# A change to a kernel

A Trainium2 kernel in raw Bass. Each change is traced through the code before it is run; then its result is given, and at the end why.

## The inputs

The reference program's inputs, by name, type and shape:

~~~text
x: float32 [32, 64, 128]
ctx_1024: float32 [32, 64, 128]
mask_BxS2_bk0: bool [32, 64]
L0_attn_in_proj_w: float32 [128, 512]
L0_attn_conv_w: float32 [256, 1, 3]
L0_attn_conv_b: float32 [256]
L0_attn_x_proj_w: float32 [256, 288]
L0_attn_dt_proj_w: float32 [256, 256]
L0_attn_dt_proj_b: float32 [256]
L0_attn_out_proj_w: float32 [256, 128]
L0_attn_A_log: float32 [256, 16]
L0_attn_D_param: float32 [256]
L0_xattn_Wq: float32 [128, 1024]
L0_xattn_Wkv: float32 [128, 2048]
L0_xattn_Wo: float32 [1024, 128]
L0_xattn_bo: float32 [128]
L0_ffn_gate_w: float32 [128, 8]
L0_ffn_gate_up_w: float32 [8, 128, 512]
L0_ffn_down_w: float32 [8, 256, 128]
L1_attn_Wqkv: float32 [128, 384]
L1_attn_bqkv: float32 [384]
L1_attn_Wproj: float32 [128, 128]
L1_attn_bproj: float32 [128]
L1_xattn_Wq: float32 [128, 128]
L1_xattn_bq: float32 [128]
L1_xattn_Wk: float32 [128, 128]
L1_xattn_bk: float32 [128]
L1_xattn_Wv: float32 [128, 128]
L1_xattn_bv: float32 [128]
L1_xattn_Wo: float32 [128, 128]
L1_xattn_bo: float32 [128]
L1_ffn_Wr: float32 [128, 8]
L1_ffn_br: float32 [8]
L1_ffn_W1: float32 [8, 128, 512]
L1_ffn_b1: float32 [8, 512]
L1_ffn_W2: float32 [8, 512, 128]
L1_ffn_b2: float32 [8, 128]
~~~

## The kernel

This version passes the check below. Parts that the changes do not touch are left out, as marked.

~~~python
from contextlib import ExitStack
import numpy as np
import concourse.bass as bass
from concourse import mybir
F32 = mybir.dt.float32
BF16 = mybir.dt.bfloat16
U8 = mybir.dt.uint8
U32 = mybir.dt.uint32
ALU = mybir.AluOpType
ACT = mybir.ActivationFunctionType
AX = mybir.AxisListType
P = 128
BATCH, S, D = 32, 64, 128
GB = 8
NG = BATCH // GB
T = GB * S
NP = T // P
TH = T // 2
GH, NH = GB // 2, NP // 2
HEADS = 16
# ... lines 21 to 24 left out
E = 8
# ... lines 26 to 36 left out
K_SIN = K_COS + S
K_HEAD = K_SIN + S
# ... lines 39 to 41 left out
K_ALL = K_HALF + NP
# ... lines 43 to 61 left out
        self.sem, self.per_group = sem, per_group
    def at(self, g, k):
        return g * self.per_group + k
def wait_alone(eng, ready, sem, value):
    value = eng.to_reg(value)
    eng.wait_ge(ready.sem, 1)
    eng.wait_ge(sem, value)
MAMBA_LINKS = 11
LAYER_LINKS = 44
def build(nc, a, out):
    with ExitStack() as ctx:
        def sb(name, shape, dt=F32):
            return ctx.enter_context(nc.sbuf_tensor(name, shape, dt))
        def signal(name, per_group=1):
            return Signal(ctx.enter_context(nc.semaphore(name)), per_group)
        ctx.enter_context(nc.allow_non_contiguous_dma(reason="per-feature vectors"))
        kc = sb("kc", [P, K_ALL])
# ... lines 79 to 94 left out
        w_r0 = sb("w_r0", [P, E])
# ... lines 96 to 104 left out
        w_qkvx = sb("w_qkvx", [P, 3 * D])
# ... lines 106 to 109 left out
        w_r1 = sb("w_r1", [P, E])
# ... lines 111 to 127 left out
        ctxT = sb("ctxT", [P, T])
        bias0 = sb("bias0", [P, T])
        q1, kT1 = sb("q1", [P, T]), bias0
# ... lines 131 to 145 left out
        gateT = sb("gateT", [P, P])
# ... lines 147 to 154 left out
        Kx = [view(8 * x, 8, "p (b h j) -> p b h j", b=GH, h=HEADS) for x in range(2)]
# ... lines 156 to 162 left out
        ps = ctx.enter_context(nc.psum_tensor("ps", [P, 8, 512], F32))
# ... lines 164 to 168 left out
        setup, a_exp, zeros_set, swapped_set = signal("setup"), signal("a_exp"), signal("zeros_set"), signal("swapped_set")
        var_ready, rstd_ready, xn_ready, xnT_done, xT_ready = (
# ... lines 171 to 173 left out
        x_kept, x_mixed = signal("x_kept"), signal("x_mixed")
# ... lines 175 to 180 left out
        bu_done, scan_done, hc_done, y_added = (signal(n, NC * N) for n in ("bu_done", "scan_done", "hc_done", "y_added"))
        yg_ready, mamba_done = signal("yg_ready"), signal("mamba_done")
        q0_done, q0_top, q0_bottom, k0_done, k0_ready = (signal(n, HP) for n in ("q0_done", "q0_top", "q0_bottom", "k0_done", "k0_ready"))
        v0_done, v0_ready, qd_zero = signal("v0_done", NP), signal("v0_ready", NP), signal("qd_zero", 2)
        s_done, s_read, exp_done, pT_done, pT_ready, o_done = (
            signal(n, 3 * NP) for n in ("s_done", "s_read", "exp_done", "pT_done", "pT_ready", "o_done"))
        shifted0, sum_ready, normed, o0_ready = (signal(n, NP) for n in ("shifted0", "sum_ready", "normed", "o0_ready"))
        max_ready, shifted1, o1_ready, o1T_done = (
            signal(n, 2 * NP) for n in ("max_ready", "shifted1", "o1_ready", "o1T_done"))
        o1T_ready = signal("o1T_ready", 2)
# ... lines 191 to 197 stand in the diff
        up_done, h1_act, h1_dve = signal("up_done", C1 * E), signal("h1_act", C1 * E // 2), signal("h1_dve", C1 * E // 2)
        down_done, acc_done = signal("down_done", 2 * E), signal("acc_done", 2 * E)
        gateT_done, gateT_ready, b2_done, b2_added = (signal(n) for n in ("gateT_done", "gateT_ready", "b2_done", "b2_added"))
        mamba_chain, layer_chain = signal("mamba_chain", MAMBA_LINKS), signal("layer_chain", LAYER_LINKS)
        block = ctx.enter_context(nc.Block())
        @block.sync
        def _(sp):
            def load(group, dst, src):
                sp.dma_start(dst, src).then_inc(weights[group].sem, 16)
# ... lines 207 to 211 left out
            def load_x(g):
                sp.dma_start(x_in[:], pairs_of(a["x"], g)).then_inc(x_loaded.sem, 16)
            def load_ctx(g):
                sp.dma_start(ctx_in[:], pairs_of(a["ctx_1024"], g)).then_inc(ctx_loaded.sem, 16)
            def load_mask(g):
                src = a["mask_BxS2_bk0"].rearrange("b s -> (b s)")[bass.ds(g * T, T)]
                sp.dma_start(mask_in[:], src.partition_broadcast(P)).then_inc(mask_loaded.sem, 16)
            def store_x(g):
                sp.wait_ge(acc_done.sem, acc_done.at(g, 2 * E))
                sp.dma_start(pairs_of(out, g), x_res[:]).then_inc(x_stored.sem, 16)
                sp.wait_ge(x_stored.sem, x_stored.at(g, 16))
                sp.nop().then_inc(out_free.sem, 1)
            sp.nop().then_inc(out_free.sem, 1)
# ... lines 225 to 263 left out
            load("moe1", w_r1[:], a["L1_ffn_Wr"])
# ... lines 265 to 267 left out
            load("moe1", w_2[:], a["L1_ffn_W2"].rearrange("e (c p) n -> p e c n", p=P))
# ... lines 269 to 283 stand in the diff
            def mm(out_ap, lhsT, rhs, start=True, stop=True):
                return pe.matmul(out_ap, lhsT, rhs, start=start, stop=stop)
            def turn_norm(g, l):
                i, bank = min(l, 1), 6 if l == 1 else 4
                pe.wait_ge(xn_ready[i].sem, xn_ready[i].at(g, max(l, 1)))
                for t in range(NP):
                    ins = pe.transpose(ps[:, bank, t * P:(t + 1) * P], xn[i][:, t, :], ident)
                ins.then_inc(xnT_done[i].sem, 1)
            def in_proj(g):
                pe.wait_ge(xT_ready[0].sem, xT_ready[0].at(g, 1))
# ... lines 294 to 311 left out
            def spread_bc(g, n, ring):
# ... lines 313 to 316 left out
                mm(ps[:, c_bank, :], sel[:, N + n:N + n + 1].to_broadcast([96, P]), bc_split[:]).then_inc(bc_spread.sem, 1)
# ... lines 318 to 339 left out
            def queries0(g, x):
                if x == 0:
                    pe.wait_ge(xT_ready[1].sem, xT_ready[1].at(g, 1))
# ... lines 343 to 351 left out
            def values0(g, p):
                q = 2 * (p % 2)
                if p < 2:
                    pe.wait_ge(q0_top.sem, q0_top.at(g, q + 2))
                    pe.wait_ge(q0_bottom.sem, q0_bottom.at(g, q + 2))
                else:
                    pe.wait_ge(k0_ready.sem, k0_ready.at(g, 4 + q + 2))
                for half in range(2):
                    cols = w_kv0[:, HP * P + half * 512:HP * P + (half + 1) * 512]
                    ins = mm(ps[:, q + half, :], ctxT[:, p * P:(p + 1) * P], cols)
                ins.then_inc(v0_done.sem, 1)
            def scores_of(g, k, p):
                if k == 0:
                    pe.wait_ge(v0_ready.sem, v0_ready.at(g, p + 1))
                    pe.wait_ge(q0_top.sem, q0_top.at(g, 4 * (p // 2 + 1)))
                    pe.wait_ge(q0_bottom.sem, q0_bottom.at(g, 4 * (p // 2 + 1)))
# ... lines 368 to 376 stand in the diff
                        pe.wait_ge(s_read.sem, s_read.at(g, k * NP + p - 1))
                bank = 2 * (p % 2)
                s_ps = ps[:, bank:bank + 2, :].rearrange("p k f -> p (k f)")
                for s2 in range(2):
                    b = 2 * (p % 2) + s2
                    if k == 0:
                        for h in range(HP):
                            at = (2 * h + s2) * S
                            ins = mm(s_ps[:, at:at + S], Qd[:, h, b, :], KT[:, p // 2, h, b * S:(b + 1) * S])
                    else:
                        for x in range(2):
                            ins = mm(ps[s2 * S:(s2 + 1) * S, bank + x, :], q1[:, (2 * p + s2) * S:(2 * p + s2 + 1) * S],
                                     Kx[p // 2][:, b, x * HP:(x + 1) * HP, :].rearrange("p h j -> p (h j)"))
                ins.then_inc(s_done.sem, 1)
            def turn_probs(g, k, p):
# ... lines 392 to 397 stand in the diff
                    pe.wait_ge(pT_ready.sem, pT_ready.at(g, k * NP + p))
# ... lines 399 to 424 left out
            def attention0(g, nxt):
# ... lines 426 to 434 left out
                scores_of(g, 0, 1)
# ... lines 436 to 442 left out
                    pe.wait_ge(z_ready.sem, z_ready.at(nxt, 2))
# ... lines 444 to 453 stand in the diff
                turn_probs(g, 0, 2)
                weigh_values0(g, 2)
# ... lines 456 to 459 left out
            def project1(g):
                turn_norm(g, 3)
                pe.wait_ge(xT_ready[1].sem, xT_ready[1].at(g, 3))
# ... lines 463 to 465 left out
                values1(xT, w_qkv1)
            def values1(src, w):
                w_v = w[:, 2 * D:].rearrange("p (h e d) -> p e h d", e=2, d=HD)
                for b in range(GB):
                    for e in range(2):
                        ins = mm(ps[e * S:(e + 1) * S, 5, b * S:(b + 1) * S], src[:, b * S:(b + 1) * S], w_v[:, e])
                ins.then_inc(v1_done.sem, 1)
            def keys_x(g):
# ... lines 474 to 486 stand in the diff
                    for s2 in range(2):
# ... lines 488 to 501 left out
            def attention1(g, k, w_p, nxt):
                for p in range(3):
                    scores_of(g, k, p)
                turn_probs(g, k, 0)
                scores_of(g, k, 3)
                turn_probs(g, k, 1)
# ... lines 508 to 530 stand in the diff
            def down(g, m, e, chunks, w):
# ... lines 532 to 542 left out
                for t in range(NP):
                    for c in range(chunks):
# ... lines 545 to 550 stand in the diff
                        if k >= 2:
                            pe.wait_ge(gated_done.sem, gated_done.at(g, k - 1))
                            pe.wait_ge(up_copied.sem, up_copied.at(g, k - 1))
# ... lines 554 to 564 stand in the diff
                        if k >= 4:
# ... lines 566 to 583 stand in the diff
            def group(g, nxt):
                pe.wait_ge(weights["attn0"].sem, need["attn0"])
                attention0(g, nxt)
# ... lines 587 to 593 stand in the diff
                if nxt is not None:
                    spread_bc(nxt, STEP_AT_NORM[3], 1)
# ... lines 596 to 598 left out
                if nxt is not None:
                    spread_bc(nxt, STEP_AT_NORM[4], 1)
                queries_x(g)
                attention1(g, 2, w_px, nxt)
# ... lines 603 to 609 stand in the diff
            in_proj(0)
# ... lines 611 to 617 left out
            with pe.Fori(0, NG - 1) as g:
# ... lines 619 to 621 left out
        def _(act):
            def copy_norm(g, l):
                i, bank = min(l, 1), 6 if l == 1 else 4
                act.wait_ge(xnT_done[i].sem, xnT_done[i].at(g, max(l, 1)))
                act.copy((xT0, xT)[i][:], ps[:, bank, :]).then_inc(xT_ready[i].sem, 1)
# ... lines 627 to 637 left out
            def copy_d(g):
                for c in range(NC):
                    act.wait_ge(xproj_done.sem, xproj_done.at(g, c + 1))
                    act.copy(d_raw[:, c, :], ps[:, 4 + c, :]).then_inc(draw_ready.sem, 1)
# ... lines 642 to 650 left out
            def decays(g, n):
                if n == 0:
                    act.wait_ge(delta_ready.sem, delta_ready.at(g, 1))
                for c in range(NC):
                    k = NC * n + c
                    if k >= 3:
                        act.wait_ge(scan_done.sem, scan_done.at(g, k - 2))
                    act.activation(decay[:, k % 3, :], delta[:, c, :], ACT.Exp,
                                   scale=a_neg[:, c, n:n + 1]).then_inc(decay_ready.sem, 1)
            def copy_ctx(g):
                act.wait_ge(ctxT_done.sem, ctxT_done.at(g, 1))
                act.copy(ctxT[:], ps[:, 7, :]).then_inc(ctxT_ready.sem, 1)
            def copy_keys0(g, x, units):
                for u in units:
                    act.wait_ge(k0_done.sem, k0_done.at(g, 4 * x + u + 1))
                    act.copy(KT[:, x, 2 * u:2 * u + 2, :].rearrange("p h t -> p (h t)"), ps[:, u, :]).then_inc(k0_ready.sem, 1)
# ... lines 667 to 672 left out
            def copy_values0(g, p):
                act.wait_ge(v0_done.sem, v0_done.at(g, p + 1))
                q = 2 * (p % 2)
                act.copy(V0[:, p % 2, :], ps[:, q:q + 2, :].rearrange("p k f -> p (k f)")).then_inc(v0_ready.sem, 1)
            def exps(g, k, p):
                if k == 0:
                    act.wait_ge(shifted0.sem, shifted0.at(g, p + 1))
                else:
                    act.wait_ge(shifted1.sem, shifted1.at(g, (k - 1) * NP + p + 1))
                act.activation(scores[:, p % 3, :], scores[:, p % 3, :], ACT.Exp).then_inc(exp_done.sem, 1)
            def copy_probs(g, k, p):
                bank = probs_bank(k, p)
                act.wait_ge(pT_done.sem, pT_done.at(g, k * NP + p + 1))
                if p >= 2:
                    act.wait_ge(o_done.sem, o_done.at(g, k * NP + p - 1))
                act.copy(probsT[:, p % 2].rearrange("p h q -> p (h q)"),
                         ps[:, bank:bank + 2, :].rearrange("p k f -> p (k f)")).then_inc(pT_ready.sem, 1)
            def copy_outputs0(g, p):
                act.wait_ge(o_done.sem, o_done.at(g, p + 1))
                at = (p % 2) * P
                act.copy(KT[:, p // 2, :, at:at + P].rearrange("p h (s i) -> p s h i", s=2),
                         ps[:, 6:8, :].rearrange("p s (h i) -> p s h i", h=HP)).then_inc(o0_ready.sem, 1)
            def attention0(g, nxt):
# ... lines 696 to 706 left out
                exps(g, 0, 1)
# ... lines 708 to 710 left out
                copy_probs(g, 0, 0)
                if nxt is not None:
                    softplus_log(nxt)
# ... lines 714 to 735 stand in the diff
            def copy_o1(g, k):
                act.wait_ge(o1T_done.sem, o1T_done.at(g, k * NP))
                act.copy(O1T[:], ps[:, 4, :]).then_inc(o1T_ready.sem, 1)
            def attention1(g, k, nxt):
                if nxt is not None:
                    decays(nxt, STEP_AT_NORM[2 + k])
                copy_norm(g, 2 + k)
                if k == 1:
                    expand(g, 1, 0)
                    expand(g, 1, 1)
# ... lines 746 to 748 left out
                exps(g, k, 0)
                copy_probs(g, k, 0)
# ... lines 751 to 775 stand in the diff
                        act.wait_ge(gu_done.sem, gu_done.at(g, k + 1))
                        if k >= 2:
# ... lines 778 to 789 stand in the diff
                        act.wait_ge(up_done.sem, up_done.at(g, k + 1))
# ... lines 791 to 805 stand in the diff
            copy_norm(0, 0)
# ... lines 807 to 810 left out
            for n in range(N):
                decays(0, n)
            copy_ctx(0)
            with act.Fori(0, NG - 1) as g:
# ... lines 815 to 817 left out
        def _(pool):
            def root(g, l):
                i = min(l, 1)
                pool.wait_ge(var_ready[i].sem, var_ready[i].at(g, max(l, 1)))
                pool.tensor_tensor(rstd[i][:], var_eps[i][:], kc[:, K_HALF:K_ALL], ALU.pow).then_inc(rstd_ready[i].sem, 1)
            def keep_x(g, last):
                if last is not None:
                    pool.wait_ge(x_mixed.sem, x_mixed.at(last, 1))
                    wait_alone(pool, zeros_set, x_loaded.sem, x_loaded.at(g, 16))
                else:
                    pool.wait_ge(x_loaded.sem, x_loaded.at(g, 16))
                pool.tensor_copy(x_keep[:], x_in[:]).then_inc(x_kept.sem, 1)
            def add_bias(g, l, x, bias):
                pool.wait_ge(xn_ready[1].sem, xn_ready[1].at(g, l))
                pool.tensor_tensor(x[:], x[:], bias[:].unsqueeze(1).to_broadcast([P, NP, D]), ALU.add).then_inc(biased.sem, 1)
# ... lines 833 to 839 left out
            def normalise(g, p):
                pool.wait_ge(sum_ready.sem, sum_ready.at(g, p + 1))
                v = scores[:, p % 3, :].rearrange("p (r j) -> p r j", j=S)
                pool.tensor_tensor(v, v, row_sum[:, p % 3, :].unsqueeze(2).to_broadcast([P, 2 * HP, S]), ALU.mult).then_inc(normed.sem, 1)
            def shift(g, k, p):
# ... lines 845 to 850 stand in the diff
                pool.memset(Qd[0:S, :, :, S:P], 0.0).then_inc(qd_zero.sem, 1)
                if last is None:
                    pool.wait_ge(qd_zero.sem, qd_zero.at(g, 1))
                else:
                    wait_alone(pool, zeros_set, qd_zero.sem, qd_zero.at(g, 1))
                pool.memset(Qd[S:P, :, :, 0:S], 0.0).then_inc(qd_zero.sem, 1)
                pool.wait_ge(qd_zero.sem, qd_zero.at(g, 2))
            def experts0(g, nxt):
                for e in range(E):
                    for c in range(C0):
# ... lines 861 to 863 left out
                        if e >= 2 and c == 0:
# ... lines 865 to 871 stand in the diff
                add_bias(g, 1, x_mix, bo0)
# ... lines 873 to 878 left out
                if nxt is not None:
                    add_y(nxt, STEP_AT_NORM[2])
                experts0(g, nxt)
                for k, name, bias in ((1, "attn1", bo1), (2, "attnx", box)):
                    root(g, 2 + k)
                    pool.wait_ge(weights[name].sem, need[name])
# ... lines 885 to 897 stand in the diff
            pool.memset(gate[:], 0.0)
            pool.memset(V1[:], 0.0).then_inc(zeros_set.sem, 1)
            for e in range(2):
                pool.wait_ge(zeros_set.sem, 1 + e)
                pool.memset(V1[e * S:(e + 1) * S, :, :, e, HD:], 1.0).then_inc(zeros_set.sem, 1)
            pool.wait_ge(zeros_set.sem, 3)
# ... lines 904 to 914 left out
        def _(dve):
# ... lines 916 to 924 left out
            def norm(g, l):
                src = (x_in, x_mix)[l] if l < 2 else x_res
                chain = mamba_chain if l < 2 else layer_chain
                i = min(l, 1)
                if l == 0:
                    dve.wait_ge(x_loaded.sem, x_loaded.at(g, 16))
                for t in range(NP):
                    ins = dve.bn_stats(stats[i][:, t, :], src[:, t, :])
                link_alone(chain, g, ins)
                for t in range(NP):
                    ins = dve.bn_aggr(mean_var[i][:, t, :], stats[i][:, t, :])
                link(chain, g, ins)
                dve.tensor_scalar(var_eps[i][:], mean_var[i][:, :, 1], LN_EPS, None, ALU.add).then_inc(var_ready[i].sem, 1)
                dve.wait_ge(rstd_ready[i].sem, rstd_ready[i].at(g, max(l, 1)))
                for t in range(NP):
                    ins = dve.tensor_scalar(xn[i][:, t, :], src[:, t, :], mean_var[i][:, t, 0:1], rstd[i][:, t:t + 1], ALU.subtract, ALU.mult)
                ins.then_inc(xn_ready[i].sem, 1)
            def conv(g):
                for c in range(NC):
# ... lines 944 to 947 left out
                    dve.scalar_tensor_tensor(u[:, :, 0:S - 1], raw[:, :, 1:S], w_conv[:, c, 2:3], u[:, :, 0:S - 1],
                                             ALU.mult, ALU.add).then_inc(conv_done.sem, 1)
# ... lines 950 to 956 left out
            def minus_abs(g):
                dve.wait_ge(z_ready.sem, z_ready.at(g, 2))
                dve.scalar_tensor_tensor(dt_e[:], dt_z[:], -1.0, dt_z[:], ALU.mult, ALU.min).then_inc(nz_ready.sem, 1)
# ... lines 960 to 966 left out
            def scan_step(g, n, ring):
                b_bank, c_bank = bc_banks(n, ring)
                dve.wait_ge(bc_spread.sem, bc_spread.at(g, n + 1))
                for c in range(NC):
# ... lines 971 to 973 left out
                    dve.tensor_tensor(state[:, k % 3, :], du[:, c, :], ps[:, b_bank, :], ALU.mult).then_inc(bu_done.sem, 1)
                for c in range(NC):
# ... lines 976 to 978 left out
                    dve.tensor_tensor_scan(state[:, k % 3, :], decay[:, k % 3, :], state[:, k % 3, :], 0.0, ALU.mult, ALU.add).then_inc(scan_done.sem, 1)
                for c in range(NC):
                    k = NC * n + c
                    dve.wait_ge(scan_done.sem, scan_done.at(g, k + 1))
                    dve.tensor_tensor(state[:, k % 3, :], state[:, k % 3, :], ps[:, c_bank, :], ALU.mult).then_inc(hc_done.sem, 1)
            def gate_y(g):
                dve.wait_ge(y_added.sem, y_added.at(g, NC * N))
                dve.wait_ge(gate_ready.sem, gate_ready.at(g, 2))
                dve.tensor_tensor(y_sum[:], y_sum[:], gate_act[:], ALU.mult).then_inc(yg_ready.sem, 1)
            def mix_x(g):
                dve.wait_ge(mamba_done.sem, mamba_done.at(g, 1))
                dve.wait_ge(x_kept.sem, x_kept.at(g, 1))
                dve.tensor_tensor(x_mix.rearrange("p t d -> p (t d)"), x_keep.rearrange("p t d -> p (t d)"), ps[:, 6, :],
                                  ALU.add).then_inc(x_mixed.sem, 1)
                dve.wait_ge(x_mixed.sem, x_mixed.at(g, 1))
            def softmax_front(g, k, p):
                dve.wait_ge(s_done.sem, s_done.at(g, k * NP + p + 1))
# ... lines 996 to 1021 left out
            def bottom_queries0(g, x):
                dve.wait_ge(qd_zero.sem, qd_zero.at(g, 2))
                for u in range(4):
                    dve.wait_ge(q0_done.sem, q0_done.at(g, 4 * x + u + 1))
                    dve.tensor_scalar(Qd[S:P, 2 * u:2 * u + 2, :, S:P], ps[S:P, u, :].rearrange("p (h b i) -> p h b i", h=2, b=GH), 0.125, None,
                                      ALU.mult).then_inc(q0_bottom.sem, 1)
            def mask_bias(g):
                dve.wait_ge(mask_loaded.sem, mask_loaded.at(g, 16))
                dve.tensor_scalar(bias0[:], mask_in[:], -NEG, NEG, ALU.mult, ALU.add).then_inc(mask_free.sem, 1)
# ... lines 1031 to 1057 left out
            def rotate(g, c):
# ... lines 1059 to 1061 left out
                for swapped, table, b in ((0, cos, b_qk1), (1, sin, b_sw1)):
                    dve.wait_ge(qk1_done.sem, qk1_done.at(g, 2 * (1 - c) + swapped + 1))
                    ins = dve.scalar_tensor_tensor(part[:, swapped, :].rearrange("p (b i) -> p b i", b=GB),
                                                   ps[:, 2 * c + swapped, :].rearrange("p (b i) -> p b i", b=GB),
                                                   b[:, c:c + 1], table, ALU.add, ALU.mult)
                link(layer_chain, g, ins)
                dst, ready = (q1, q1_rot) if c == 0 else (kT1, k1_rot)
                dve.tensor_tensor(dst[:], part[:, 0, :], part[:, 1, :], ALU.add).then_inc(ready.sem, 1)
            def add_value_bias(g, k):
                dve.wait_ge(v1_done.sem, v1_done.at(g, k))
                for e in range(2):
                    r = slice(e * S, (e + 1) * S)
# ... lines 1074 to 1087 stand in the diff
                dve.wait_ge(o_done.sem, o_done.at(g, k * NP + p + 1))
                o_ps = ps[:, 6 + p % 2, 0:HEADS * (HD + 1)].rearrange("p (h f) -> p h f", h=HEADS)
                link(layer_chain, g, dve.reciprocal(row_sum[:, p % 3, :], o_ps[:, :, HD]))
                dve.tensor_tensor(O1[:, p % 2].rearrange("p (h d) -> p h d", h=HEADS), o_ps[:, :, 0:HD],
                                  row_sum[:, p % 3, :].unsqueeze(2).to_broadcast([P, HEADS, HD]), ALU.mult).then_inc(o1_ready.sem, 1)
            def attention1(g, k, nxt):
                norm(g, 2 + k)
                if nxt is not None:
# ... lines 1096 to 1117 stand in the diff
                link(layer_chain, g, dve.tensor_tensor(x_flat, x_flat, ps[:, 0, :], ALU.add))
            def routing(g, m):
# ... lines 1120 to 1123 left out
                else:
                    link_alone(layer_chain, g, dve.tensor_tensor(logits[:], ps_l, br1[:].unsqueeze(1).to_broadcast([P, NP, E]), ALU.add))
# ... lines 1126 to 1142 left out
            def accumulate(g, m, e):
# ... lines 1144 to 1148 left out
                for t in range(NP):
                    ins = dve.scalar_tensor_tensor(x_res[:, t, :], ps[:, 4 + e % 2, t * P:(t + 1) * P], gate[:, t, e:e + 1],
                                                   x_res[:, t, :], ALU.mult, ALU.add)
                ins.then_inc(acc_done.sem, 1)
            def experts0(g, nxt):
                for e in range(E + 1):
                    for c in range(C0 if e < E else 0):
                        k = e * C0 + c
# ... lines 1157 to 1163 stand in the diff
                dve.wait_ge(acc_done.sem, acc_done.at(g, E))
            def experts1(g, nxt):
                for e in range(E + 1):
                    for c in range(1, C1 if e < E else 0, 2):
                        k = e * C1 + c
                        dve.wait_ge(up_done.sem, up_done.at(g, k + 1))
                        if e >= 2 and c == 1:
# ... lines 1171 to 1204 stand in the diff
            dve.wait_ge(a_exp.sem, 1)
            dve.tensor_scalar(a_neg[:], a_neg[:], -1.0, None, ALU.mult)
            dve.tensor_copy(sel[:], kc[0:96, K_SEL:K_IOTA]).then_inc(setup.sem, 1)
            dve.wait_ge(setup.sem, 1)
            norm(0, 0)
# ... lines 1210 to 1225 left out
            with dve.Fori(0, NG - 1) as g:
                group(g, g + 1)
            group(NG - 1, None)
def probs_bank(k, p):
    return 4 if k == 0 or p < 2 else 2 * (p % 2)
# ... lines 1231 to 1237 stand in the diff
    return x.rearrange("(b s) i d -> (s i) b d", s=2)[:, bass.ds(g * NP, NP), :]
# ... lines 1239 to 1256 left out
~~~

## The check

Each version is built for the chip and then run in the instruction-level simulator with its race detector on. The run must end, and the outputs must be finite and agree with the reference within bounds. A version can fail by a data race, a semaphore race, a deadlock, NaN or inf, wrong values, a read of memory that it has not written, or a refusal by the build. The simulator fills memory that was never written with NaN and refuses most reads of bytes that still belong to an earlier tile. The race detector takes semaphore waits and drains, with what follows from them, as order. Queue order serves between TensorE's matmuls and transposes, except in the row-tile case below; on another engine it does not order a compute instruction's write after an earlier compute instruction's read, whatever the distance. It also counts as data races, when nothing orders them, two engines on one PSUM bank and 32-partition quadrant, reads included; two matmuls from different row tiles of one tiling mode into one bank and quadrant; and two Pool instructions in which different Q7 cores both read or both write the same 16 partitions, the cores being counted from each operand's start partition. A wait on an engine's compute instruction covers its earlier compute instructions. Most reads of SBUF or PSUM bytes last written under another tensor's name are refused, padding included.

## Change 1, to the kernel above

~~~diff
--- before.py
+++ after.py
@@ -191,7 +191,8 @@
         attn_done = signal("attn_done", 3)
         qk1_done, v1_done = signal("qk1_done", 6), signal("v1_done", 2)
         q1_rot, q1_lin, k1_rot, k1_lin = signal("q1_rot"), signal("q1_lin"), signal("k1_rot"), signal("k1_lin")
-        v1_ready, kx_dve, kx_act = signal("v1_ready", 2), signal("kx_dve", 4), signal("kx_act", 4)
+        v1_ready = signal("v1_ready", 2)
+        kx_dve, kx_act, kx_pool = signal("kx_dve", 2), signal("kx_act", 4), signal("kx_pool", 4)
         route_done, top_ready, tope_ready, gate_w = signal("route_done", 2), signal("top_ready", 2), signal("tope_ready", 2), signal("gate_w", 2)
         gu_done, tanh_done, up_copied, gated_done, h0_done = (
             signal(n, C0 * E) for n in ("gu_done", "tanh_done", "up_copied", "gated_done", "h0_done"))
@@ -269,15 +270,22 @@
             sp.wait_ge(zeros_set.sem, 1)
             for t in range(NP):
                 load("moe1", b_2[32 * t:32 * t + E, t, :], a["L1_ffn_b2"])
-            with sp.Fori(0, NG - 1) as g:
-                sp.wait_ge(x_kept.sem, x_kept.at(g, 1))
-                sp.wait_ge(xn_ready[0].sem, xn_ready[0].at(g, 1))
-                load_x(g + 1)
+            def load_next(g):
                 sp.wait_ge(ctxT_done.sem, ctxT_done.at(g, 1))
                 load_ctx(g + 1)
                 wait_alone(sp, zeros_set, mask_free.sem, mask_free.at(g, 1))
                 load_mask(g + 1)
+            def load_x_after(g):
+                wait_alone(sp, zeros_set, x_kept.sem, x_kept.at(g, 1))
+                wait_alone(sp, zeros_set, xn_ready[0].sem, xn_ready[0].at(g, 1))
+                load_x(g + 1)
+            load_x_after(0)
+            with sp.Fori(0, NG - 2) as g:
+                load_next(g)
+                load_x_after(g + 1)
                 store_x(g)
+            load_next(NG - 2)
+            store_x(NG - 2)
             store_x(NG - 1)
         @block.tensor
         def _(pe):
@@ -368,9 +376,10 @@
                     pe.wait_ge(k0_ready.sem, k0_ready.at(g, 4 * (p // 2 + 1)))
                 else:
                     if p % 2 == 0:
-                        pe.wait_ge(kx_dve.sem, kx_dve.at(g, 2 * (k - 1) + p // 2 + 1))
+                        pe.wait_ge(kx_pool.sem, kx_pool.at(g, 2 * (k - 1) + p // 2 + 1))
                         pe.wait_ge(kx_act.sem, kx_act.at(g, 2 * (k - 1) + p // 2 + 1))
                     if p == 0:
+                        pe.wait_ge(kx_dve.sem, kx_dve.at(g, k))
                         q1_ready = q1_rot if k == 1 else q1_lin
                         pe.wait_ge(q1_ready.sem, q1_ready.at(g, 1))
                     if p >= 2:
@@ -392,6 +401,8 @@
                 if k == 0:
                     pe.wait_ge(normed.sem, normed.at(g, p + 1))
                 else:
+                    if p == 0:
+                        pe.wait_ge(v1_ready.sem, v1_ready.at(g, k))
                     pe.wait_ge(exp_done.sem, exp_done.at(g, k * NP + p + 1))
                 bank = probs_bank(k, p)
                 if p >= 1 and bank == 4:
@@ -444,10 +455,10 @@
                 keys0(g, 1, (0, 1))
                 weigh_values0(g, 0)
                 keys0(g, 1, (2, 3))
+                values0(g, 2)
                 turn_probs(g, 0, 1)
-                values0(g, 2)
+                scores_of(g, 0, 2)
                 weigh_values0(g, 1)
-                scores_of(g, 0, 2)
                 values0(g, 3)
                 scores_of(g, 0, 3)
                 attn0_out(g, (0, 1))
@@ -474,13 +485,13 @@
                 pe.wait_ge(pT_ready.sem, pT_ready.at(g, NP + 2))
                 mm(ps[:, 5, :], w_qkvx[:, D:2 * D], ctxT[:]).then_inc(qk1_done.sem, 1)
             def queries_x(g):
+                pe.wait_ge(k1_lin.sem, k1_lin.at(g, 1))
+                values1(ctxT, w_qkvx)
                 turn_norm(g, 4)
                 pe.wait_ge(xT_ready[1].sem, xT_ready[1].at(g, 4))
                 mm(ps[:, 0, :], w_qkvx[:, 0:D], xT[:]).then_inc(qk1_done.sem, 1)
             def weigh_values1(g, k, p):
                 pe.wait_ge(pT_ready.sem, pT_ready.at(g, k * NP + p + 1))
-                if p == 0:
-                    pe.wait_ge(v1_ready.sem, v1_ready.at(g, k))
                 if p >= 2:
                     pe.wait_ge(o1_ready.sem, o1_ready.at(g, (k - 1) * NP + p - 1))
                 for h in range(HP):
@@ -508,23 +519,17 @@
                 if nxt is not None:
                     pe.wait_ge(hc_done.sem, hc_done.at(nxt, NC * (STEP_AT_NORM[2 + k] + 1)))
                 weigh_values1(g, k, 0)
-                if k == 1:
-                    keys_x(g)
                 for p in (1, 2):
                     turn_probs(g, k, p + 1)
                     weigh_values1(g, k, p)
+                    if k == 1 and p == 1:
+                        keys_x(g)
                     turn_o1(g, k, p - 1)
                 weigh_values1(g, k, 3)
-                if k == 1:
-                    pe.wait_ge(k1_lin.sem, k1_lin.at(g, 1))
-                    values1(ctxT, w_qkvx)
                 turn_o1(g, k, 2)
                 turn_o1(g, k, 3)
                 attn1_out(g, k, w_p)
             def route(g, m, w_r):
-                l = 2 if m == 0 else 5
-                turn_norm(g, l)
-                pe.wait_ge(xT_ready[1].sem, xT_ready[1].at(g, l))
                 for t in range(NP):
                     ins = mm(ps[:, 5, t * E:(t + 1) * E], xT[:, t * P:(t + 1) * P], w_r[:])
                 ins.then_inc(route_done.sem, 1)
@@ -545,6 +550,8 @@
                         ins = mm(ps[:, 4 + e % 2, t * P:(t + 1) * P], hidden[:, e % 2, c, t * P:(t + 1) * P], w[:, e, c, :], c == 0, c == chunks - 1)
                 ins.then_inc(down_done.sem, 1)
             def experts0(g, nxt):
+                turn_norm(g, 2)
+                pe.wait_ge(xT_ready[1].sem, xT_ready[1].at(g, 2))
                 for e in range(E + 1):
                     for c in range(C0 if e < E else 0):
                         k = e * C0 + c
@@ -554,11 +561,15 @@
                         q = 2 * (k % 2)
                         mm(ps[:, q, :], w_gu[:, e, c * P:(c + 1) * P], xT[:])
                         mm(ps[:, q + 1, :], w_gu[:, e, F0 + c * P:F0 + (c + 1) * P], xT[:]).then_inc(gu_done.sem, 1)
-                    if e < STEPS_MOE and nxt is not None:
+                    if e == 0:
+                        route(g, 0, w_r0)
+                    if 1 <= e <= STEPS_MOE and nxt is not None:
                         spread_bc(nxt, step_in_moe(0, e), 1)
                     if e >= 1:
                         down(g, 0, e - 1, C0, w_dn)
             def experts1(g, nxt):
+                turn_norm(g, 5)
+                pe.wait_ge(xT_ready[1].sem, xT_ready[1].at(g, 5))
                 for e in range(E + 1):
                     for c in range(C1 if e < E else 0):
                         k = e * C1 + c
@@ -566,18 +577,19 @@
                             by = h1_act if k % 2 == 0 else h1_dve
                             pe.wait_ge(by.sem, by.at(g, (k - 4) // 2 + 1))
                         mm(ps[:, k % 4, :], w_1[:, e, c * P:(c + 1) * P], xT[:]).then_inc(up_done.sem, 1)
-                    if e < STEPS_MOE and nxt is not None:
+                    if 1 <= e <= STEPS_MOE and nxt is not None:
                         spread_bc(nxt, step_in_moe(1, e), 1)
                     if e == 0:
+                        route(g, 1, w_r1)
+                    if e == 1:
                         pe.wait_ge(gate_w.sem, gate_w.at(g, 2))
                         pe.transpose(ps[:, 4, 0:P], gate.rearrange("p t e -> p (t e)"), ident).then_inc(gateT_done.sem, 1)
                         pe.wait_ge(gateT_ready.sem, gateT_ready.at(g, 1))
                         for t in range(NP):
                             ins = mm(ps[:, 5, t * P:(t + 1) * P], gateT[:], b_2[:, t, :])
                         ins.then_inc(b2_done.sem, 1)
-                    if e == STEPS_MOE + 1 and nxt is not None:
+                    if e == E and nxt is not None:
                         mamba_out(nxt)
-                    if e == E and nxt is not None:
                         turn_ctx(nxt)
                     if e >= 1:
                         down(g, 1, e - 1, C1, w_2)
@@ -587,7 +599,6 @@
                 pe.wait_ge(weights["moe0"].sem, need["moe0"])
                 if nxt is not None:
                     spread_bc(nxt, STEP_AT_NORM[2], 1)
-                route(g, 0, w_r0)
                 experts0(g, nxt)
                 pe.wait_ge(weights["attn1"].sem, need["attn1"])
                 pe.wait_ge(swapped_set.sem, 1)
@@ -603,7 +614,6 @@
                 pe.wait_ge(weights["moe1"].sem, need["moe1"])
                 if nxt is not None:
                     spread_bc(nxt, STEP_AT_NORM[5], 1)
-                route(g, 1, w_r1)
                 experts1(g, nxt)
             pe.wait_ge(weights["mamba"].sem, need["mamba"])
             turn_norm(0, 0)
@@ -714,22 +724,23 @@
                 copy_keys0(g, 1, (0, 1))
                 copy_keys0(g, 1, (2, 3))
                 copy_outputs0(g, 0)
+                copy_values0(g, 2)
                 copy_probs(g, 0, 1)
-                copy_values0(g, 2)
                 copy_outputs0(g, 1)
+                exps(g, 0, 2)
                 copy_values0(g, 3)
-                exps(g, 0, 2)
+                copy_probs(g, 0, 2)
                 exps(g, 0, 3)
-                for p in (2, 3):
-                    copy_probs(g, 0, p)
-                    copy_outputs0(g, p)
+                copy_outputs0(g, 2)
+                copy_probs(g, 0, 3)
+                copy_outputs0(g, 3)
             def expand(g, k, x):
                 if x == 0:
                     k1_ready = k1_rot if k == 1 else k1_lin
                     act.wait_ge(k1_ready.sem, k1_ready.at(g, 1))
                 if k == 2:
                     act.wait_ge(s_done.sem, s_done.at(g, k * NP - 2 + 2 * x))
-                for h in range(HEADS - 6, HEADS):
+                for h in range(HEADS - 6, HEADS) if x == 0 else range(HEADS - 6):
                     ins = act.mul(Kx[x][:, :, h, :], kT1[:, x * TH:(x + 1) * TH].rearrange("p (b j) -> p b j", b=GH),
                                   kc[:, K_HEAD + h:K_HEAD + h + 1])
                 ins.then_inc(kx_act.sem, 1)
@@ -751,25 +762,27 @@
                 exps(g, k, 1)
                 exps(g, k, 2)
                 copy_probs(g, k, 1)
+                copy_probs(g, k, 2)
+                exps(g, k, 3)
                 if k == 1:
                     act.wait_ge(qk1_done.sem, qk1_done.at(g, 5))
                     act.activation(kT1[:], ps[:, 5, :], ACT.Identity, bias=b_qkx[:, 1:2]).then_inc(k1_lin.sem, 1)
-                copy_probs(g, k, 2)
-                exps(g, k, 3)
                 copy_probs(g, k, 3)
                 copy_o1(g, k)
                 if k == 1:
                     expand(g, 2, 0)
                     expand(g, 2, 1)
-            def route(g, m, nxt):
-                if nxt is not None:
-                    decays(nxt, STEP_AT_NORM[2 if m == 0 else 5])
-                copy_norm(g, 2 if m == 0 else 5)
+            def exp_top(g, m):
                 act.wait_ge(top_ready.sem, top_ready.at(g, m + 1))
                 act.activation(top_e[:], top_e[:], ACT.Exp).then_inc(tope_ready.sem, 1)
+            def before_experts(g, m, nxt):
+                l = 2 if m == 0 else 5
+                if nxt is not None:
+                    decays(nxt, STEP_AT_NORM[l])
+                copy_norm(g, l)
             def experts0(g, nxt):
                 for e in range(E):
-                    if e < STEPS_MOE and nxt is not None:
+                    if 1 <= e <= STEPS_MOE and nxt is not None:
                         decays(nxt, step_in_moe(0, e))
                     for c in range(C0):
                         k = e * C0 + c
@@ -778,12 +791,11 @@
                             act.wait_ge(h0_done.sem, h0_done.at(g, k - 1))
                         act.activation(gated[:, k % 2, :], ps[:, 2 * (k % 2), :], ACT.Tanh, scale=0.5).then_inc(tanh_done.sem, 1)
                         act.copy(up_copy[:, k % 2, :], ps[:, 2 * (k % 2) + 1, :]).then_inc(up_copied.sem, 1)
+                    if e == 0:
+                        exp_top(g, 0)
             def experts1(g, nxt):
                 for e in range(E):
-                    if e == 1:
-                        act.wait_ge(gateT_done.sem, gateT_done.at(g, 1))
-                        act.copy(gateT[:], ps[:, 4, 0:P]).then_inc(gateT_ready.sem, 1)
-                    if e < STEPS_MOE and nxt is not None:
+                    if 1 <= e <= STEPS_MOE and nxt is not None:
                         decays(nxt, step_in_moe(1, e))
                     for c in range(0, C1, 2):
                         k = e * C1 + c
@@ -791,15 +803,20 @@
                         if e >= 2 and c == 0:
                             act.wait_ge(down_done.sem, down_done.at(g, E + e - 1))
                         act.activation(hidden[:, e % 2, c, :], ps[:, k % 4, :], ACT.Relu, bias=b_1[:, e, c:c + 1]).then_inc(h1_act.sem, 1)
+                    if e == 0:
+                        exp_top(g, 1)
+                    if e == 1:
+                        act.wait_ge(gateT_done.sem, gateT_done.at(g, 1))
+                        act.copy(gateT[:], ps[:, 4, 0:P]).then_inc(gateT_ready.sem, 1)
                 if nxt is not None:
                     copy_ctx(nxt)
             def group(g, nxt):
                 attention0(g, nxt)
-                route(g, 0, nxt)
+                before_experts(g, 0, nxt)
                 experts0(g, nxt)
                 attention1(g, 1, nxt)
                 attention1(g, 2, nxt)
-                route(g, 1, nxt)
+                before_experts(g, 1, nxt)
                 experts1(g, nxt)
             act.wait_ge(weights["mamba"].sem, need["mamba"])
             act.activation(a_neg[:], a_neg[:], ACT.Exp).then_inc(a_exp.sem, 1)
@@ -845,6 +862,16 @@
                 pool.wait_ge(max_ready.sem, max_ready.at(g, (k - 1) * NP + p + 1))
                 v = scores[:, p % 3, :].rearrange("p (r j) -> p r j", j=S)
                 pool.tensor_tensor(v, v, row_max[:, p % 3, :].unsqueeze(2).to_broadcast([P, 2 * HP, S]), ALU.subtract).then_inc(shifted1.sem, 1)
+            def expand(g, k, x):
+                if x == 0:
+                    k1_ready = k1_rot if k == 1 else k1_lin
+                    pool.wait_ge(k1_ready.sem, k1_ready.at(g, 1))
+                if k == 2:
+                    pool.wait_ge(s_done.sem, s_done.at(g, k * NP - 2 + 2 * x))
+                first, n = (6, 4) if x == 0 else (HEADS - 6, 6)
+                heads = kc[:, K_HEAD + first:K_HEAD + first + n].unsqueeze(1).unsqueeze(3).to_broadcast([P, GH, n, S])
+                keys = kT1[:, x * TH:(x + 1) * TH].rearrange("p (b j) -> p b j", b=GH).unsqueeze(2).to_broadcast([P, GH, n, S])
+                pool.tensor_tensor(Kx[x][:, :, first:first + n, :], keys, heads, ALU.mult).then_inc(kx_pool.sem, 1)
             def zero_qd(g, last):
                 if last is not None:
                     wait_alone(pool, zeros_set, s_done.sem, s_done.at(last, 3 * NP))
@@ -865,7 +892,7 @@
                             pool.wait_ge(down_done.sem, down_done.at(g, e - 1))
                         pool.tensor_tensor(hidden[:, e % 2, c, :], gated[:, k % 2, :], up_copy[:, k % 2, :],
                                            ALU.mult).then_inc(h0_done.sem, 1)
-                    if e < STEPS_MOE and nxt is not None:
+                    if 1 <= e <= STEPS_MOE and nxt is not None:
                         add_y(nxt, step_in_moe(0, e))
             def group(g, nxt):
                 pool.wait_ge(weights["attn0"].sem, need["attn0"])
@@ -885,13 +912,19 @@
                     add_bias(g, 2 + k, x_res, bias)
                     if nxt is not None:
                         add_y(nxt, STEP_AT_NORM[2 + k])
+                    if k == 1:
+                        expand(g, 1, 0)
+                        expand(g, 1, 1)
                     for p in range(NP):
                         shift(g, k, p)
+                    if k == 1:
+                        expand(g, 2, 0)
+                        expand(g, 2, 1)
                 root(g, 5)
                 if nxt is not None:
                     add_y(nxt, STEP_AT_NORM[5])
                     zero_qd(nxt, g)
-                    for e in range(STEPS_MOE):
+                    for e in range(1, STEPS_MOE + 1):
                         add_y(nxt, step_in_moe(1, e))
                     root(nxt, 1)
             pool.memset(b_2[:], 0.0)
@@ -1074,14 +1107,13 @@
                     bias = (bv1 if k == 1 else bvx)[r].rearrange("p (h e d) -> p e h d", h=HP, e=2)[:, e].unsqueeze(1).to_broadcast([S, GB, HP, HD])
                     ins = dve.tensor_tensor(V1[r, :, :, e, 0:HD], ps[r, 5, :].rearrange("p (b h d) -> p b h d", b=GB, h=HP), bias, ALU.add)
                 ins.then_inc(v1_ready.sem, 1)
-            def expand(g, k, x):
-                if x == 0:
-                    k1_ready = k1_rot if k == 1 else k1_lin
-                    dve.wait_ge(k1_ready.sem, k1_ready.at(g, 1))
+            def expand(g, k):
+                k1_ready = k1_rot if k == 1 else k1_lin
+                dve.wait_ge(k1_ready.sem, k1_ready.at(g, 1))
                 if k == 2:
-                    dve.wait_ge(s_done.sem, s_done.at(g, k * NP - 2 + 2 * x))
-                for h in range(HEADS - 6):
-                    ins = dve.tensor_scalar(Kx[x][:, :, h, :], kT1[:, x * TH:(x + 1) * TH].rearrange("p (b j) -> p b j", b=GH),
+                    dve.wait_ge(s_done.sem, s_done.at(g, k * NP - 2))
+                for h in range(6):
+                    ins = dve.tensor_scalar(Kx[0][:, :, h, :], kT1[:, 0:TH].rearrange("p (b j) -> p b j", b=GH),
                                             kc[:, K_HEAD + h:K_HEAD + h + 1], None, ALU.mult)
                 ins.then_inc(kx_dve.sem, 1)
             def scale_outputs(g, k, p):
@@ -1096,22 +1128,19 @@
                     scan_step(nxt, STEP_AT_NORM[2 + k], 1)
                 if k == 1:
                     rotate(g, 1)
-                    expand(g, 1, 0)
+                    expand(g, 1)
                     rotate(g, 0)
                     add_value_bias(g, 1)
                     dve.wait_ge(q1_rot.sem, q1_rot.at(g, 1))
-                else:
-                    expand(g, 2, 1)
                 softmax_front(g, k, 0)
-                if k == 1:
-                    expand(g, 1, 1)
+                if k == 2:
+                    add_value_bias(g, 2)
                 for p in range(1, NP):
                     softmax_front(g, k, p)
                 for p in range(NP):
                     scale_outputs(g, k, p)
                 if k == 1:
-                    add_value_bias(g, 2)
-                    expand(g, 2, 0)
+                    expand(g, 2)
                 dve.wait_ge(attn_done.sem, attn_done.at(g, 1 + k))
                 dve.wait_ge(biased.sem, biased.at(g, 1 + k))
                 x_flat = x_res.rearrange("p t d -> p (t d)")
@@ -1157,7 +1186,9 @@
                         dve.wait_ge(tanh_done.sem, tanh_done.at(g, k + 1))
                         dve.scalar_tensor_tensor(gated[:, k % 2, :], gated[:, k % 2, :], 1.0, ps[:, 2 * (k % 2), :],
                                                  ALU.add, ALU.mult).then_inc(gated_done.sem, 1)
-                    if e < STEPS_MOE and nxt is not None:
+                    if e == 0:
+                        routing(g, 0)
+                    if 1 <= e <= STEPS_MOE and nxt is not None:
                         scan_step(nxt, step_in_moe(0, e), 1)
                     if e >= 1:
                         accumulate(g, 0, e - 1)
@@ -1171,34 +1202,34 @@
                             dve.wait_ge(down_done.sem, down_done.at(g, E + e - 1))
                         dve.tensor_scalar(hidden[:, e % 2, c, :], ps[:, k % 4, :], b_1[:, e, c:c + 1], 0.0, ALU.add,
                                           ALU.max).then_inc(h1_dve.sem, 1)
-                    if e < STEPS_MOE and nxt is not None:
+                    if e == 0:
+                        routing(g, 1)
+                    if 1 <= e <= STEPS_MOE and nxt is not None:
                         scan_step(nxt, step_in_moe(1, e), 1)
-                    if e == 0:
+                    if e == 1:
                         dve.wait_ge(b2_done.sem, b2_done.at(g, 1))
                         x_flat = x_res.rearrange("p t d -> p (t d)")
                         dve.tensor_tensor(x_flat, x_flat, ps[:, 5, :], ALU.add).then_inc(b2_added.sem, 1)
                         dve.wait_ge(b2_added.sem, b2_added.at(g, 1))
-                    if e == STEPS_MOE and nxt is not None:
+                    if e == STEPS_MOE + 1 and nxt is not None:
                         gate_y(nxt)
+                    if e == E and nxt is not None:
+                        mix_x(nxt)
+                        norm(nxt, 1)
                     if e >= 1:
                         accumulate(g, 1, e - 1)
-                    if e == STEPS_MOE + 1 and nxt is not None:
-                        mix_x(nxt)
-                        norm(nxt, 1)
             def group(g, nxt):
                 links.update({mamba_chain: 0, layer_chain: 0})
                 attention0(g, nxt)
                 norm(g, 2)
                 if nxt is not None:
                     scan_step(nxt, STEP_AT_NORM[2], 1)
-                routing(g, 0)
                 experts0(g, nxt)
                 attention1(g, 1, nxt)
                 attention1(g, 2, nxt)
                 norm(g, 5)
                 if nxt is not None:
                     scan_step(nxt, STEP_AT_NORM[5], 1)
-                routing(g, 1)
                 experts1(g, nxt)
                 assert links == {mamba_chain: 0 if nxt is None else MAMBA_LINKS, layer_chain: LAYER_LINKS}, list(links.values())
             dve.wait_ge(weights["mamba"].sem, need["mamba"])
@@ -1231,7 +1262,7 @@
 STEP_AT_NORM = {2: 0, 3: 7, 4: 8, 5: 9}
 STEPS_MOE = 6
 def step_in_moe(m, e):
-    return (1, 10)[m] + e
+    return (1, 10)[m] + e - 1
 def bc_banks(n, ring):
     return (6, 7) if ring == 1 else (4 + n % 2, 6 + n % 2)
 def pairs_of(x, g):
~~~

### Trace

1. Hunks in order.
   - Signals: `kx_dve` drops to 2 per group; `kx_pool` (4) is new.
   - SP: x loads run one group ahead; the loop has NG-2 trips.
   - PE: scores waits; `v1_ready` moves to `turn_probs`.
   - PE attention0: `values0(2)` and `scores_of(2)` move earlier. `values1(ctxT)` moves to `queries_x`, `keys_x` after the p=1 weighing (bank 5).
   - PE experts: norms at the start, `route` inside e=0 (bank 5), gate transpose and b2 at e=1 (banks 4, 5), `mamba_out` at e=E (bank 6).
   - ACT: attention0 order, `Kx` heads, k=1 order, `exp_top`, gateT copy.
   - Pool: new `expand`; `add_y` for e=1..6.
   - DVE: smaller `expand`, moved `add_value_bias(2)`, `routing`, b2 add, `gate_y`, `mix_x`, `norm(nxt, 1)`.
   - `step_in_moe` gains -1.

2. SP trips. NG=4. `load_x_after(0)` loads x of group 1. The loop has g=0,1: `load_x_after(g + 1)` loads groups 2 and 3. `load_next` loads context and mask 1, 2, then 3 after the loop. Stores are 0, 1, 2, 3. Every group is loaded once and in bounds. Can `load_x_after(g + 1)` block `store_x(g)` for ever? `x_kept` and `xn_ready[0]` of g+1 are produced while group g runs, since x-side work is done for `nxt`, and x of g+1 was loaded a trip earlier. No cycle. Those two waits also cover both printed readers of `x_in`, `keep_x` and `norm(g, 0)`.

3. Head coverage. x=0: DVE 0..5, Pool 6..9 (`(6, 4)`), ACT 10..15. x=1: ACT 0..9, Pool 10..15. All 16, disjoint. PE waits `kx_pool` and `kx_act` at 1, 2 for k=1 and 3, 4 for k=2, and `kx_dve` at k. DVE increments once per k, the others twice. The counts agree.

4. Pool `expand` operands. Output [128, 4, n, 64], keys broadcast over n, heads broadcast over b and j: three free dims, all SBUF. The Trainium skill bars GpSimd from PSUM, and each core works on its own 16 partitions. Before k=2, `s_done.at(g, k * NP - 2 + 2 * x)` is 6 and 8, so scores p=0,1 and then p=2,3 have finished with `Kx[0]` and `Kx[1]`. For k=1, `k1_rot` follows DVE's wait on `qk1_done`, behind all PE work of experts0. Older readers of that storage are ordered.

5. `kT1` rewrite. ACT writes it after `qk1_done` 5. PE issues `keys_x` after scores p=3, and p=2 waited `kx_pool` 2 and `kx_act` 2, p=0 `kx_dve` 1. All rotated-key reads precede. A later DVE write to `bias0`, the same buffer, follows DVE's wait on `s_done` of k=2, p=2, which PE issued after `kx_pool` 4. Closed.

6. Bank 5 in attention1. Turns p=0,1 use banks 4 and 5; `keys_x` waits `pT_ready` NP+2. `values1(ctxT)` then waits `k1_lin`, the ACT read of bank 5. In k=2, turn p=0 would overwrite the values; DVE now adds their bias after `softmax_front(g, k, 0)`, so exp alone no longer covers it. The added `pe.wait_ge(v1_ready.sem, v1_ready.at(g, k))` does. V1 is rewritten after `v1_done` 2, issued after every k=1 weighing. Closed.

7. Attention1 cycles. ACT now does probs 2, exps 3, `k1_lin`, probs 3. PE does turn 2, weigh 1, `keys_x`, turn 3. Probs 2 needs turn 2 and weigh 0; `k1_lin` needs `keys_x`, which needs only probs 1; turn 3 needs exps 3, already issued. Pool's `expand(2, 1)` needs `s_done` 8 and `k1_lin`, neither of which awaits `root(g, 4)`. No cycle.

8. Attention0. `values0(2)` waits `k0_ready` 6, writing banks 0,1. ACT overwrites `V0[0]` after `copy_outputs0(0)` waited `o_done` 1, and `V0[1]` after `o_done` 2. `scores_of(2)` waits `v0_ready` 3, whose ACT copy precedes probs 1. Exps 2 then needs scores 2, issued before weigh 1. `copy_values0(3)` follows it, and scores 3 awaits that copy; exps 3 follows probs 2, which awaits turn 2 and thus exps 2 only. DVE's attention0 order is left out; the printed edges form no cycle.

9. Experts0 with e=0. `route` fills bank 5 after the first up products. DVE's `routing` follows its gated work, ACT's `exp_top` follows its e=0 work, so neither blocks the other. Bank 5 is next written by `down(g, 0, 1)` at e=2. Its hidden input comes from Pool after `gated_done` of e=1, which DVE issues after routing; if `down` waits for its input, that orders the logits' read.

10. Experts1 with e=1. `gate_w` 2 precedes the transpose into bank 4 and b2 into bank 5, so the logits are read. ACT copies gateT after its e=1 hidden work, and those up products were issued before the transpose. `gateT_ready` precedes `down(g, 1, 0)` on bank 4. DVE waits `b2_done` after step 10's scan, which PE spread before the transpose. No cycle.

11. Does `down(g, 1, 1)`, bank 5 at PE e=2, wait for DVE's read of b2? DVE previously read b2 in e=0, before its h1 of e=1, so a wait on `h1_dve` of e=1 covered it. Now the read `dve.tensor_tensor(x_flat, x_flat, ps[:, 5, :], ALU.add).then_inc(b2_added.sem, 1)` follows h1 of e=1 and the scan. The h1 counts up to k=7 no longer reach it, and a spread wait on step 10 would not either. The waits of `down` (lines 532 to 542) are left out. Eleven lines leave room for a wait on `b2_added` besides the hidden and accumulator waits; the printed code does not settle it. The Trainium skill's PSUM page makes a PE write beside a VectorE read in one bank and quadrant a collision, so this stays a possible fault.

12. Steps and tail. `step_in_moe` gives 1..6 and 10..15 for e=1..6; with 0, 7, 8, 9 all 16 occur, in the same order on PE, ACT, DVE and Pool. At e=7 DVE does `gate_y`; at e=8 PE does `mamba_out` (bank 6) and `turn_ctx` (bank 7), then `down(7)`. DVE's `mix_x` needs only `mamba_done`, then `norm(nxt, 1)` needs Pool's `root(nxt, 1)`, after all `add_y`. `yg_ready` follows the last scan's bank reads. Link totals are unchanged: only placement moves, and each sequence is sequential on DVE.

13. Forecast. No certain fault appears. The riskiest new access visible is the k=2 turn into bank 5 after the value-bias read, closed by the moved `v1_ready` wait. The remaining doubt is step 11, a bank 5 race if `down` lacks a wait on the b2 read. A dedicated `b2_added` signal makes such a wait plausible but unproven. A pass is the likelier outcome.

Verdict before the run: it passes the check (chance of passing: 68 in 100).

### Result

The version passed the check.

## Why change 1 passed

A near version failed with a semaphore race:

~~~text
SemaphoreRace: PE (I-966) waits for semaphore $184 kx_other >= 1, which can be met by DVE (I-5178) (incremented it to 1) and also by Pool (I-3987) (incremented it to 2): on hardware the wait may pass after either.
~~~

From that version to this one (the hunks that bear on the fault; 16 others are left out):

~~~diff
--- before.py
+++ after.py
@@ -192,5 +192,6 @@
         qk1_done, v1_done = signal("qk1_done", 6), signal("v1_done", 2)
         q1_rot, q1_lin, k1_rot, k1_lin = signal("q1_rot"), signal("q1_lin"), signal("k1_rot"), signal("k1_lin")
-        v1_ready, kx_other, kx_act = signal("v1_ready", 2), signal("kx_other", 4), signal("kx_act", 4)
+        v1_ready = signal("v1_ready", 2)
+        kx_dve, kx_act, kx_pool = signal("kx_dve", 2), signal("kx_act", 4), signal("kx_pool", 4)
         route_done, top_ready, tope_ready, gate_w = signal("route_done", 2), signal("top_ready", 2), signal("tope_ready", 2), signal("gate_w", 2)
         gu_done, tanh_done, up_copied, gated_done, h0_done = (
@@ -376,7 +377,8 @@
                 else:
                     if p % 2 == 0:
-                        pe.wait_ge(kx_other.sem, kx_other.at(g, 2 * (k - 1) + p // 2 + 1))
+                        pe.wait_ge(kx_pool.sem, kx_pool.at(g, 2 * (k - 1) + p // 2 + 1))
                         pe.wait_ge(kx_act.sem, kx_act.at(g, 2 * (k - 1) + p // 2 + 1))
                     if p == 0:
+                        pe.wait_ge(kx_dve.sem, kx_dve.at(g, k))
                         q1_ready = q1_rot if k == 1 else q1_lin
                         pe.wait_ge(q1_ready.sem, q1_ready.at(g, 1))
@@ -861,12 +863,14 @@
                 v = scores[:, p % 3, :].rearrange("p (r j) -> p r j", j=S)
                 pool.tensor_tensor(v, v, row_max[:, p % 3, :].unsqueeze(2).to_broadcast([P, 2 * HP, S]), ALU.subtract).then_inc(shifted1.sem, 1)
-            def expand(g, k):
-                k1_ready = k1_rot if k == 1 else k1_lin
-                pool.wait_ge(k1_ready.sem, k1_ready.at(g, 1))
+            def expand(g, k, x):
+                if x == 0:
+                    k1_ready = k1_rot if k == 1 else k1_lin
+                    pool.wait_ge(k1_ready.sem, k1_ready.at(g, 1))
                 if k == 2:
-                    pool.wait_ge(s_done.sem, s_done.at(g, k * NP))
-                heads = kc[:, K_HEAD + HEADS - 6:K_HEAD + HEADS].unsqueeze(1).unsqueeze(3).to_broadcast([P, GH, 6, S])
-                keys = kT1[:, TH:T].rearrange("p (b j) -> p b j", b=GH).unsqueeze(2).to_broadcast([P, GH, 6, S])
-                pool.tensor_tensor(Kx[1][:, :, HEADS - 6:, :], keys, heads, ALU.mult).then_inc(kx_other.sem, 1)
+                    pool.wait_ge(s_done.sem, s_done.at(g, k * NP - 2 + 2 * x))
+                first, n = (6, 4) if x == 0 else (HEADS - 6, 6)
+                heads = kc[:, K_HEAD + first:K_HEAD + first + n].unsqueeze(1).unsqueeze(3).to_broadcast([P, GH, n, S])
+                keys = kT1[:, x * TH:(x + 1) * TH].rearrange("p (b j) -> p b j", b=GH).unsqueeze(2).to_broadcast([P, GH, n, S])
+                pool.tensor_tensor(Kx[x][:, :, first:first + n, :], keys, heads, ALU.mult).then_inc(kx_pool.sem, 1)
             def zero_qd(g, last):
                 if last is not None:
@@ -910,14 +914,16 @@
                         add_y(nxt, STEP_AT_NORM[2 + k])
                     if k == 1:
-                        expand(g, 1)
+                        expand(g, 1, 0)
+                        expand(g, 1, 1)
                     for p in range(NP):
                         shift(g, k, p)
                     if k == 1:
-                        expand(g, 2)
+                        expand(g, 2, 0)
+                        expand(g, 2, 1)
                 root(g, 5)
                 if nxt is not None:
                     add_y(nxt, STEP_AT_NORM[5])
                     zero_qd(nxt, g)
-                    for e in range(STEPS_MOE):
+                    for e in range(1, STEPS_MOE + 1):
                         add_y(nxt, step_in_moe(1, e))
                     root(nxt, 1)
@@ -1107,8 +1113,8 @@
                 if k == 2:
                     dve.wait_ge(s_done.sem, s_done.at(g, k * NP - 2))
-                for h in range(HEADS - 6):
+                for h in range(6):
                     ins = dve.tensor_scalar(Kx[0][:, :, h, :], kT1[:, 0:TH].rearrange("p (b j) -> p b j", b=GH),
                                             kc[:, K_HEAD + h:K_HEAD + h + 1], None, ALU.mult)
-                ins.then_inc(kx_other.sem, 1)
+                ins.then_inc(kx_dve.sem, 1)
             def scale_outputs(g, k, p):
                 dve.wait_ge(o_done.sem, o_done.at(g, k * NP + p + 1))
~~~

Head expansion is now shared by three engines, and PE must know which part of `Kx` is finished. The rule behind the message is that an increment which a wait does not count must be ordered after the wait or after the increments that the wait counts.

In the near version DVE wrote `Kx[0]` and Pool wrote `Kx[1]`, and both ended in `.then_inc(kx_other.sem, 1)`. For k=1 Pool's part waited only on `k1_rot`, so nothing ordered it after DVE's or after PE's wait. PE's `scores_of` at p=0 waits `kx_other` >= 1 and reads `Kx[0]`. The message shows DVE and Pool as the two increments that can meet that wait; had Pool come first, a count of 1 would not have meant that DVE's heads were written. An early read of those heads is not shown: at p=0 PE also waits on `q1_rot`, and in the DVE order printed for this version `rotate(g, 0)` raises it after `expand(g, 1)`.

Here each signal has one producer. DVE's single increment per k goes to `kx_dve`, which PE awaits at p=0 with `pe.wait_ge(kx_dve.sem, kx_dve.at(g, k))`. Pool's two go to `kx_pool`, awaited at 1 and 2 for k=1 and at 3 and 4 for k=2, and ACT's two go to `kx_act`. So a count names exactly which heads of which half exist. For k=2 the rewrites wait on `s_done` 6 and 8, after PE's k=1 reads of the two halves.

On a chip. No chip run of this version is shown, and a pass in the simulator leaves that open.

The trace in hindsight. The forecast was right. Step 3 came nearest: it separated the heads by engine and matched each count to its wait, but never asked whether a single engine raises each semaphore, and step 13 ranked the `v1_ready` move as the riskiest access.

Step 8 is false in "awaits turn 2 and thus exps 2 only": `turn_probs(g, 0, 2)` also waits `pT_ready` at 2 and stands in PE order behind `values0(g, 3)` and `scores_of(g, 0, 3)`. ACT has issued `copy_probs(g, 0, 1)` and `copy_values0(g, 3)` by then, so no cycle follows. Step 12 is false in "needs only `mamba_done`": `mix_x` also waits on `x_kept`, which Pool raises in `keep_x`.

Step 11's "up to k=7" guesses `C1`, which is left out. Its bank 5 doubt, and step 9's condition on `down`, rested on left-out lines; the pass settles both for the checker.

To carry over. When work that one engine signalled is split between engines, check for every wait that each increment it does not count is ordered after the wait or after the increments it counts; matching totals do not show which part is finished.
